# A change to a kernel

A Trainium2 kernel in Tile. Each change is traced through the code before it is run; then its result is given, and at the end why.

## The inputs

From the reference program:

~~~python
kernel_name = 'mk_decoder_preln_d2_seqx_r4_d5b6ad'
~~~

The reference program's inputs, by name, type and shape:

~~~text
x: float32 [4, 512, 256]
ctx_512: float32 [4, 1024, 128]
L0_attn_Wq: float32 [256, 256]
L0_attn_bq: float32 [256]
L0_attn_Wk: float32 [256, 256]
L0_attn_bk: float32 [256]
L0_attn_Wv: float32 [256, 256]
L0_attn_bv: float32 [256]
L0_xattn_Wk: float32 [256, 256]
L0_xattn_bk: float32 [256]
L0_xattn_Wq: float32 [256, 256]
L0_xattn_bq: float32 [256]
L0_xattn_Wv: float32 [256, 256]
L0_xattn_bv: float32 [256]
L0_xattn_Wck: float32 [128, 256]
L0_xattn_bck: float32 [256]
L0_xattn_Wcq: float32 [256, 256]
L0_xattn_bcq: float32 [256]
L0_xattn_Wcv: float32 [128, 256]
L0_xattn_bcv: float32 [256]
L0_xattn_Wp: float32 [256, 256]
L0_xattn_bp: float32 [256]
L0_ffn_weight: float32 [256, 256]
L0_ffn_bias: float32 [256]
L1_attn_W_qkv: float32 [256, 768]
L1_attn_b_qkv: float32 [768]
L1_attn_W_out: float32 [256, 256]
L1_attn_b_out: float32 [256]
L1_attn_w_sur: float32 [256]
L1_attn_b_sur: float32 []
L1_attn_threshold: float32 []
L1_xattn_ln1_g: float32 [256]
L1_xattn_ln1_b: float32 [256]
L1_xattn_ln2_g: float32 [256]
L1_xattn_ln2_b: float32 [256]
L1_xattn_a1_wq: float32 [16, 256, 32]
L1_xattn_a1_wk: float32 [16, 256, 32]
L1_xattn_a1_wv: float32 [16, 256, 32]
L1_xattn_a1_li1_w: float32 [512, 256]
L1_xattn_a1_li1_b: float32 [256]
L1_xattn_a1_lnx_g: float32 [256]
L1_xattn_a1_lnx_b: float32 [256]
L1_xattn_a1_lny_g: float32 [256]
L1_xattn_a1_lny_b: float32 [256]
L1_xattn_a1_ln3_g: float32 [256]
L1_xattn_a1_ln3_b: float32 [256]
L1_xattn_a1_li2_w: float32 [256, 1024]
L1_xattn_a1_li2_b: float32 [1024]
L1_xattn_a1_li3_w: float32 [1024, 256]
L1_xattn_a1_li3_b: float32 [256]
L1_xattn_a2_wq: float32 [16, 256, 32]
L1_xattn_a2_wk: float32 [16, 128, 32]
L1_xattn_a2_wv: float32 [16, 128, 32]
L1_xattn_a2_li1_w: float32 [512, 256]
L1_xattn_a2_li1_b: float32 [256]
L1_xattn_a2_lnx_g: float32 [256]
L1_xattn_a2_lnx_b: float32 [256]
L1_xattn_a2_lny_g: float32 [128]
L1_xattn_a2_lny_b: float32 [128]
L1_xattn_a2_ln3_g: float32 [256]
L1_xattn_a2_ln3_b: float32 [256]
L1_xattn_a2_li2_w: float32 [256, 1024]
L1_xattn_a2_li2_b: float32 [1024]
L1_xattn_a2_li3_w: float32 [1024, 256]
L1_xattn_a2_li3_b: float32 [256]
L1_ffn_Wg: float32 [256, 8]
L1_ffn_bg: float32 [8]
L1_ffn_W1: float32 [8, 256, 1024]
L1_ffn_b1: float32 [8, 1024]
L1_ffn_W2: float32 [8, 1024, 256]
L1_ffn_b2: float32 [8, 256]
~~~

## The kernel

This version passes the check below. Parts that the changes do not touch are left out, as marked.

~~~python
from contextlib import ExitStack
import numpy as np
import concourse.bass as bass
import concourse.tile as tile
from concourse import mybir
from concourse._compat import with_exitstack
from concourse.masks import make_identity
F32 = mybir.dt.float32
I32 = mybir.dt.int32
AF = mybir.ActivationFunctionType
ALU = mybir.AluOpType
AX = mybir.AxisListType
ACT = mybir.EngineType.Activation
P = 128
B, T, C = 4, 512, 256
TC, CC = 1024, 128
NT = T // P
NCT = TC // P
NTILE = B * NT
NEG = -1.0e30
@with_exitstack
def decoder_kernel(ctx: ExitStack, tc: tile.TileContext, a: dict, out: bass.AP):
    nc = tc.nc
    V, G, S, PE = nc.vector, nc.gpsimd, nc.scalar, nc.tensor
    def ts(i, n=P):
        return slice(i * n, (i + 1) * n)
    def mid_bc(ap, n):
        return ap.unsqueeze(1).to_broadcast([ap.shape[0], n, ap.shape[1]])
    def last_bc(ap, n):
        return ap.unsqueeze(len(ap.shape)).to_broadcast([*ap.shape, n])
    def pool(stack, name, bufs):
        return stack.enter_context(tc.tile_pool(name=name, bufs=bufs, reuse_waits="tile"))
    const = pool(ctx, "const", 1)
    small = pool(ctx, "small", 4)
    zpool = pool(ctx, "z", 2)
    psum = ctx.enter_context(tc.tile_pool(name="psum", bufs=2, space=bass.MemoryType.PSUM))
    def ps_sc():
        return psum.tile([P, 2, 512], F32, name="ps_sc", tag="sc")
    def ps_acc():
        return psum.tile([P, 512], F32, name="ps_acc", tag="acc")
    def ps_m():
        return psum.tile([P, 512], F32, name="ps_m", tag="m")
    x = const.tile([P, NTILE, C], F32, name="x", tag="x")
    for b in range(B):
        nc.sync.dma_start(x[:, ts(b, NT), :], a["x"][b].rearrange("(t p) c -> p t c", p=P))
    ident = const.tile([P, P], F32, name="ident", tag="ident")
    make_identity(nc, ident)
    def causal(name, sign):
        t = const.tile([P, P], F32, name=name, tag=name)
        G.memset(t, 0.0)
        G.affine_select(
            out=t, in_=t, pattern=[[-sign, P]], compare_op=ALU.is_ge, fill=NEG, base=0, channel_multiplier=sign
        )
        return t
    cmask, cmaskT = causal("cmask", 1), causal("cmaskT", -1)
    def block_first(hs):
        t = const.tile([P, P], F32, name=f"blk{hs}", tag=f"blk{hs}")
        G.memset(t, 0.0)
        for j in range(P // hs):
            G.memset(t[hs * j : hs * j + 1, hs * j : hs * (j + 1)], 1.0)
        return t
    blk = {32: block_first(32), 64: block_first(64)}
    aug64 = const.tile([P, 1], F32, name="aug64", tag="aug64")
# ... lines 64 to 66 left out
    vaug64 = const.tile([P, 2, 64], F32, name="vaug64", tag="vaug64")
    G.memset(vaug64, 0.0)
    G.memset(vaug64[:, :, 0:1], 1.0)
    def load(pl, name, src, shape, tag=None, eng=None):
        t = pl.tile(shape, F32, name=name, tag=tag or name)
        (eng or nc.sync).dma_start(t, src)
        return t
    def load_bc(pl, name, n):
        t = pl.tile([P, 1, n], F32, name=name, tag=name)
        nc.sync.dma_start(t, a[name].partition_broadcast(P))
        return t.rearrange("p o n -> p (o n)")
    def rows(name):
        return a[name].rearrange("(c p) n -> p c n", p=P)
    def ln_stats(src, n):
        st = small.tile([P, n, 6], F32, name="ln_st", tag="ln_st")
        mv = small.tile([P, n, 2], F32, name="ln_mv", tag="ln_mv")
        for i in range(n):
            V.bn_stats(st[:, i, :], src[:, i, :])
            V.bn_aggr(mv[:, i, :], st[:, i, :])
        ve = small.tile([P, n], F32, name="ln_ve", tag="ln_ve")
        V.tensor_scalar_add(ve, mv[:, :, 1], 1e-5)
        r = small.tile([P, n], F32, name="ln_r", tag="ln_r")
        S.activation(r, ve, AF.Sqrt)
        V.reciprocal(r, r)
        t = small.tile([P, n], F32, name="ln_t", tag="ln_t")
        V.tensor_mul(t, r, r)
        V.tensor_mul(t, t, ve)
        V.tensor_scalar(t, t, -0.5, 1.5, ALU.mult, ALU.add)
        V.tensor_mul(r, r, t)
        return mv, r
    def ln(src, n=NT, c=C, dst=None):
        mv, r = ln_stats(src, n)
        z = zpool.tile([P, n, c], F32, name="ln_z", tag="ln_z") if dst is None else dst
        for i in range(n):
            V.tensor_scalar(z[:, i, :], src[:, i, :], mv[:, i, 0:1], r[:, i : i + 1], ALU.subtract, ALU.mult)
        return z
    def to_T(z, evac, nch=2):
        for c in range(nch):
            ps = ps_m()
            for t in range(NT):
                PE.transpose(ps[:, ts(t)], z[:, t, ts(c)], ident)
            evac(c, ps)
    def copy_T(z, dst):
        to_T(z, lambda c, ps: (S.copy if c % 2 else V.tensor_copy)(dst[:, c, :], ps))
    def add_to(dst, ps):
        V.tensor_add(dst, ps, dst)
    def attention(wk, ptp, qT, kT, v, nkt, mode, scale, hs, dst):
        nh_ = P // hs
        halves = nkt * P // 512
        mx = small.tile([P, NT, nh_, halves], F32, name="mx", tag=f"mx{hs}_{halves}")
        for qt in range(NT):
            for pr in range(nh_ // 2):
                for hf in range(halves):
                    ps = ps_sc()
                    n = (qt + 1) * P if mode == "causal" else 512
                    for jj in range(2):
                        r = ts(2 * pr + jj, hs)
                        PE.matmul(
                            ps[:, jj, 0:n], qT[r, ts(qt)], kT[r, hf * 512 : hf * 512 + n], start=True, stop=True
                        )
                    if mode == "causal":
                        V.tensor_add(ps[:, :, ts(qt)], ps[:, :, ts(qt)], mid_bc(cmask, 2))
                    V.tensor_reduce(mx[:, qt, ts(pr, 2), hf], ps[:, :, 0:n], AX.X, ALU.max)
        nm = wk.tile([P, NT, P], F32, name="nm", tag="nm")
        G.memset(nm, 0.0)
        V.tensor_reduce(
            nm.rearrange("p t (j s) -> p t j s", s=hs)[:, :, :, 0], mx, AX.X, ALU.max, negate=True
        )
        ps = ps_m()
        for qt in range(NT):
            PE.transpose(ps[:, ts(qt)], nm[:, qt, :], ident)
        qa = wk.tile([P, T], F32, name="qa", tag="qa")
        V.tensor_add(qa, ps, qT)
        acc = ps_acc()
        for kt in range(nkt):
            c0 = kt * P if mode == "causal" else 0
            last = kt == nkt - 1
            for pr in range(nh_ // 2):
# ... lines 145 to 150 left out
                pt = ptp.tile([P, 2, T], F32, name="pt", tag="pt")
                S.activation(pt[:, :, c0:], ps[:, :, c0:], AF.Exp, scale=scale)
                if mode == "anti":
                    diag = pt[:, :, ts(kt)]
                    ptm = ptp.tile([P, 2, P], F32, name="ptm", tag="ptm")
# ... lines 156 to 175 left out
        o = wk.tile([P, T], F32, name="o", tag="o")
        S.copy(o, acc)
        ps = ps_m()
        PE.matmul(ps, blk[hs], o, start=True, stop=True)
        r = wk.tile([P, T], F32, name="r", tag="r")
        V.reciprocal(r, ps)
        G.tensor_mul(dst, o, r)
    def proj_T(dst, w, src, cols, nch, bias=None):
        for h in range(src.shape[-1] // 512):
            ps = ps_m()
            for c in range(nch):
                PE.matmul(ps, w[:, c, cols], src[:, c, ts(h, 512)], start=c == 0, stop=c == nch - 1)
            if bias is None:
                S.copy(dst[:, ts(h, 512)], ps)
            else:
                S.activation(dst[:, ts(h, 512)], ps, AF.Identity, bias=bias)
    def proj_v(dst, w, src, cols, nch, bias):
        for h in range(src.shape[-1] // 512):
            ps = ps_m()
            for t in range(4):
                for c in range(nch):
                    PE.matmul(
                        ps[:, ts(t)], src[:, c, ts(4 * h + t)], w[:, c, cols], start=c == 0, stop=c == nch - 1
                    )
            V.tensor_add(dst[:, ts(h, 4), :], ps.rearrange("p (t n) -> p t n", n=P), mid_bc(bias, 4))
    def l0_attn(w1, bc1):
        with ExitStack() as st:
            wk = pool(st, "l1", 2)
            for b in range(B):
                xb = x[:, ts(b, NT), :]
                hT = wk.tile([P, 2, T], F32, name="hT", tag="hT")
                copy_T(ln(xb), hT)
                qkT = wk.tile([P, 4, T], F32, name="qkT", tag="qkT")
                k3 = wk.tile([P, NT, C], F32, name="k3", tag="k3")
                for t in range(NT):
                    ps = ps_acc()
                    for c in range(2):
                        PE.matmul(ps, hT[:, c, ts(t)], w1[:, c, 0:512], start=c == 0, stop=c == 1)
                    qk = wk.tile([P, 2, C], F32, name="qk", tag="qk")
                    V.tensor_add(qk, ps.rearrange("p (h n) -> p h n", n=C), bc1[:, 0:512].rearrange("p (h n) -> p h n", n=C))
                    nmx = small.tile([P, 2], F32, name="nmx", tag="nmx")
                    V.tensor_reduce(nmx, qk, AX.X, ALU.max, negate=True)
                    sm = small.tile([P, 2], F32, name="sm", tag="sm")
                    for h in range(2):
                        S.activation(qk[:, h, :], qk[:, h, :], AF.Exp, bias=nmx[:, h : h + 1], accum_out=sm[:, h : h + 1])
                    V.reciprocal(sm, sm)
                    for h in range(2):
                        V.tensor_scalar_mul(qk[:, h, :], qk[:, h, :], sm[:, h : h + 1])
                    ps = ps_m()
                    for c in range(2):
                        PE.matmul(ps[:, 0:C], hT[:, c, ts(t)], w1[:, c, 512:768], start=c == 0, stop=c == 1)
                    vb = wk.tile([P, C], F32, name="vb", tag="vb")
                    V.tensor_add(vb, ps[:, 0:C], bc1[:, 512:768])
                    G.tensor_mul(k3[:, t, :], vb, qk[:, 1, :])
                    ps = ps_m()
                    for h in range(2):
                        for c in range(2):
                            PE.transpose(ps[:, ts(2 * h + c)], qk[:, h, ts(c)], ident)
                    S.copy(qkT[:, :, ts(t)], ps.rearrange("p (h n) -> p h n", n=P))
                klT = wk.tile([P, 2, 64], F32, name="klT", tag="klT")
                for c in range(2):
                    V.tensor_reduce(
                        klT[:, c, :], qkT[:, 2 + c, :].rearrange("p (l s) -> p l s", s=8), AX.X, ALU.add
                    )
                V.tensor_scalar_mul(klT, klT, 0.125)
                ps = ps_m()
                for t in range(NT):
                    for c in range(2):
                        PE.matmul(ps[:, ts(t, 64)], qkT[:, 2 + c, ts(t)], klT[:, c, :], start=c == 0, stop=c == 1)
                k2 = wk.tile([P, NT, 64], F32, name="k2", tag="k2")
                V.tensor_copy(k2, ps[:, 0:256].rearrange("p (t n) -> p t n", n=64))
                ps = ps_m()
                for t in range(NT):
                    PE.matmul(ps[0:64, 0:C], k2[:, t, :], k3[:, t, :], start=t == 0, stop=t == NT - 1)
                md = wk.tile([64, C], F32, name="md", tag="md")
                V.tensor_copy(md, ps[0:64, 0:C])
                ps = ps_m()
                for c in range(2):
                    PE.matmul(ps[0:64, :], klT[:, c, :], qkT[:, c, :], start=c == 0, stop=c == 1)
                k1 = wk.tile([64, T], F32, name="k1", tag="k1")
                S.copy(k1, ps[0:64, :])
                for t in range(NT):
                    ps = ps_m()
                    PE.matmul(ps[:, 0:C], k1[:, ts(t)], md, start=True, stop=True)
                    add_to(xb[:, t, :], ps[:, 0:C])
    def context_T(ctxT, cnT, pvc):
        with ExitStack() as st:
            cp = pool(st, "ctx", 2)
            for b in range(B):
                for h in range(2):
                    ct = cp.tile([P, NT, CC], F32, name="ct", tag="ct")
                    nc.sync.dma_start(ct, a["ctx"][b, ts(h, 512), :].rearrange("(t p) c -> p t c", p=P))
                    raw, nrm = ctxT[:, b, 0, ts(h, 512)], cnT[:, b, 0, ts(h, 512)]
                    to_T(ct, lambda c, ps: S.copy(raw, ps), nch=1)
                    to_T(
                        ln(ct, c=CC),
                        lambda c, ps: V.tensor_scalar(nrm, ps, pvc[:, 0:1], pvc[:, 1:2], ALU.mult, ALU.add),
                        nch=1,
                    )
    def l0_xattn(w, wc, wp, bq, bc2, ctxT):
        with ExitStack() as st:
            wk = pool(st, "l2", 2)
            ptp = pool(st, "l2p", 3)
            yp = pool(st, "l2y", 1)
            for b in range(B):
                xb = x[:, ts(b, NT), :]
                cb = ctxT[:, b, :, :]
                hT = wk.tile([P, 2, T], F32, name="hT", tag="hT")
                copy_T(ln(xb), hT)
                G.tensor_add(xb, xb, mid_bc(bc2[:, 1024:1280], NT))
                yT = yp.tile([P, 4, T], F32, name="yT", tag="yT")
                for g in range(4):
                    cols = ts(g)
                    qT = wk.tile([P, T], F32, name="qT", tag="qT")
                    kT = wk.tile([P, T], F32, name="kT", tag="kT")
                    v = wk.tile([P, NT, P], F32, name="v", tag="v")
                    proj_T(qT, w["q"], hT, cols, 2, bq[:, g : g + 1])
                    proj_T(kT, w["k"], hT, cols, 2, bq[:, 4 + g : 5 + g])
                    proj_v(v, w["v"], hT, cols, 2, bc2[:, g * P : (g + 1) * P])
                    qcT = wk.tile([P, T], F32, name="qcT", tag="qcT")
                    kcT = wk.tile([P, TC], F32, name="kcT", tag="kcT")
                    vc = wk.tile([P, NCT, P], F32, name="vc", tag="vc")
                    proj_T(qcT, w["cq"], hT, cols, 2, bq[:, 8 + g : 9 + g])
                    proj_T(kcT, wc["ck"], cb, cols, 1, bq[:, 12 + g : 13 + g])
                    proj_v(vc, wc["cv"], cb, cols, 1, bc2[:, 512 + g * P : 512 + (g + 1) * P])
                    yc = wk.tile([P, T], F32, name="yc", tag="yc")
                    attention(wk, ptp, qT, kT, v, NT, "causal", 0.25, 32, yT[:, g, :])
                    attention(wk, ptp, qcT, kcT, vc, NCT, "full", 0.25, 32, yc)
                    G.tensor_add(yT[:, g, :], yT[:, g, :], yc)
                for t in range(NT):
                    ps = ps_m()
                    for g in range(4):
                        PE.matmul(ps[:, 0:C], yT[:, g, ts(t)], wp[:, g, :], start=g == 0, stop=g == 3)
                    add_to(xb[:, t, :], ps[:, 0:C])
    def quantise(wk, z, n, name):
        nb = n * 8
        zb = z.rearrange("p t (k s) -> p (t k) s", s=32)
        def big(nm):
            return wk.tile([P, nb, 32], F32, name=nm, tag=f"{name}_{nm}")
        sc = wk.tile([P, nb], F32, name="sc", tag=f"{name}_sc")
        V.tensor_reduce(sc, zb, AX.X, ALU.max, apply_absolute_value=True)
        V.tensor_scalar(sc, sc, 1.0 / 7.5, 1e-30, ALU.mult, ALU.max)
        rs = wk.tile([P, nb], F32, name="rs", tag=f"{name}_rs")
        V.reciprocal(rs, sc)
        v = big("v")
        V.tensor_mul(v, zb, last_bc(rs, 32))
        V.tensor_scalar(v, v, -7.5, 7.5, ALU.max, ALU.min)
        s = big("s")
        t = big("t")
        G.tensor_mul(t, v, v)
        V.tensor_scalar(s, t, 4.0, 1.0, ALU.is_ge, ALU.add)
        V.tensor_scalar(t, t, 16.0, 2.0, ALU.is_ge, ALU.mult)
        G.tensor_add(s, s, t)
        V.tensor_scalar_mul(t, s, 1.5 * 2.0**20)
        r = big("r")
        G.tensor_add(r, v, t)
        G.tensor_sub(r, r, t)
        G.tensor_sub(v, r, v)
        V.scalar_tensor_tensor(t, s, 0.0625, v, ALU.mult, ALU.is_le)
        V.scalar_tensor_tensor(t, t, 0.125, s, ALU.mult, ALU.mult)
        G.tensor_sub(r, r, t)
        G.tensor_mul(r, r, last_bc(sc, 32))
        return r.rearrange("p (t k) s -> p t (k s)", k=8)
    def l0_ffn(wn, bc3):
        with ExitStack() as st:
            wk = pool(st, "l3", 2)
            one = pool(st, "l3w", 1)
            wd = quantise(one, wn, 2, "w")
            wT = one.tile([P, 2, C], F32, name="wT", tag="wT")
            for c in range(2):
                ps = ps_m()
                for o in range(2):
                    PE.transpose(ps[:, ts(o)], wd[:, o, ts(c)], ident)
                V.tensor_copy(wT[:, c, :], ps[:, 0:C])
            for b in range(B):
                xb = x[:, ts(b, NT), :]
                xd = quantise(wk, ln(xb), NT, "x")
                hT = wk.tile([P, 2, T], F32, name="hT", tag="hT")
                copy_T(xd, hT)
                G.tensor_add(xb, xb, mid_bc(bc3, NT))
                for t in range(NT):
                    ps = ps_m()
                    for c in range(2):
                        PE.matmul(ps[:, 0:C], hT[:, c, ts(t)], wT[:, c, :], start=c == 0, stop=c == 1)
                    add_to(xb[:, t, :], ps[:, 0:C])
    def l1_attn(wqkv, wo, bc4):
        with ExitStack() as st:
# ... lines 363 to 365 left out
            bpos = one.tile([P, 1], F32, name="bpos", tag="bpos")
            bneg = one.tile([P, 1], F32, name="bneg", tag="bneg")
            hb = one.tile([P, 1], F32, name="hb", tag="hb")
# ... lines 369 to 371 left out
            thr = bc4[:, 1281:1282]
            def horner(dst, m, coef):
                V.tensor_scalar_mul(dst, m, coef[0])
                for c in coef[1:]:
                    V.scalar_tensor_tensor(dst, dst, c, m, ALU.add, ALU.mult)
                V.tensor_scalar_add(dst, dst, 1.0)
            def stage_qkv(b):
                xb = x[:, ts(b, NT), :]
                z = ln(xb)
                hT = wk.tile([P, 2, T], F32, name="hT", tag="hT")
                copy_T(z, hT)
                G.tensor_add(xb, xb, mid_bc(bc4[:, 768:1024], NT))
                spk = wk.tile([P, NT], F32, name="spk", tag="spk")
# ... lines 385 to 389 left out
                qk = one.tile([P, NT, 32, 16], F32, name="qk", tag="qk")
                v = wk.tile([P, NT, C], F32, name="v", tag="v")
                mk = wk.tile([P, NT, 32], F32, name="mk", tag="mk")
                for t in range(NT):
# ... lines 394 to 402 left out
                    sq = one.tile([P, 32, 16], F32, name="sq", tag="sq")
# ... lines 404 to 407 left out
                def sm_tile(nm):
                    return one.tile([P, NT * 32], F32, name=nm, tag=nm)
# ... lines 410 to 424 left out
                mi = wk.tile([P, NT * 32], I32, name="mi", tag="mi")
# ... lines 426 to 435 left out
                qT = one.tile([P, 4, T], F32, name="qT4", tag="qT4")
                kT = one.tile([P, 4, T], F32, name="kT4", tag="kT4")
                for t in range(NT):
                    hy = one.tile([P, 32, 32], F32, name="hy", tag="hy")
# ... lines 440 to 449 left out
            def stage_dist(u, qt, hh):
                n = (qt + 1) * P
                s = wk.tile([P, 8, T], F32, name="s", tag="s")
                for gg in range(2):
                    g = 2 * hh + gg
                    for pr in range(2):
# ... lines 456 to 459 left out
                        mh = wk.tile([P, 2, T], F32, name="mh", tag="mh")
                        V.tensor_scalar_max(mh[:, :, 0:n], ps[:, :, 0:n], 0.5 + 2.0**-24)
                        sp = wk.tile([P, 2, T], F32, name="sp", tag="sp")
# ... lines 463 to 467 left out
            def stage_out(u, qt, hh, s, y):
# ... lines 469 to 477 left out
                lm = small.tile([P, 8], F32, name="lm", tag="lm")
# ... lines 479 to 481 left out
                sm = small.tile([P, 8], F32, name="sm8", tag="sm8")
# ... lines 483 to 488 left out
                for gg in range(2):
                    pt = one.tile([P, NT, 4, P], F32, name="ptT", tag="ptT")
# ... lines 491 to 506 left out
                if hh == 1:
# ... lines 508 to 511 left out
                    yT = wk.tile([P, 2, P], F32, name="yT", tag="yT")
# ... lines 513 to 517 left out
            with tc.manual_schedule(engines={ACT}):
                pending = None
                for b in range(B):
# ... lines 521 to 524 left out
                    for qt in range(NT):
                        y = wk.tile([P, 16, 16], F32, name="y", tag="y")
# ... lines 527 to 531 left out
                stage_out(*pending)
    def affine(dst, src, g, b):
        G.tensor_mul(dst, src, mid_bc(g, NT))
        G.tensor_add(dst, dst, mid_bc(b, NT))
    def l1_xattn(cnT):
        with ExitStack() as st:
# ... lines 538 to 543 left out
            def weights(pfx, nk):
                w = {}
                w["q"] = load(one, "wq", rows(f"{pfx}_wq"), [P, 2, 1024], eng=nc.sync)
                w["k"] = load(one, "wk", rows(f"{pfx}_wk"), [P, nk, 1024], tag="wk", eng=nc.sync)
                w["v"] = load(one, "wv", rows(f"{pfx}_wv"), [P, nk, 1024], tag="wv", eng=nc.sync)
                w["li1"] = load(one, "li1", rows(f"{pfx}_li1"), [P, 8, C], eng=nc.sync)
                w["li2"] = load(one, "li2", rows(f"{pfx}_li2"), [P, 2, 1024], eng=nc.sync)
                w["li3"] = load(one, "li3", rows(f"{pfx}_li3"), [P, 8, C], eng=nc.sync)
                return w
            def mha(w, pv, x1, b, cross, bl1, bl3):
                xnT = wk.tile([P, 2, T], F32, name="xnT", tag="xnT")
                ynT = None if cross else xp.tile([P, 2, T], F32, name="ynT", tag="ynT")
                def evac(c, ps):
                    V.tensor_scalar(xnT[:, c, :], ps, pv[:, c : c + 1], pv[:, 2 + c : 3 + c], ALU.mult, ALU.add)
                    if not cross:
                        V.tensor_scalar(ynT[:, c, :], ps, pv[:, 4 + c : 5 + c], pv[:, 6 + c : 7 + c], ALU.mult, ALU.add)
                to_T(ln(x1), evac)
                kv, nkc, nkt = (cnT[:, b, :, :], 1, NCT) if cross else (ynT, 2, NT)
                yT = xp.tile([P, 8, T], F32, name="yT5", tag="wide")
                for g in range(8):
                    qT = wk.tile([P, T], F32, name="qT", tag="qT")
                    kT = wk.tile([P, nkt * P], F32, name="kT", tag="kT")
                    v = wk.tile([P, nkt, P], F32, name="v", tag="v")
# ... lines 567 to 570 left out
                xo = xp.tile([P, NT, C], F32, name="xo", tag="xo")
# ... lines 572 to 577 left out
                nT = wk.tile([P, 2, T], F32, name="nT", tag="xnT")
                def evac3(c, ps):
                    V.tensor_scalar(nT[:, c, :], ps, pv[:, 8 + c : 9 + c], pv[:, 10 + c : 11 + c], ALU.mult, ALU.add)
# ... lines 581 to 583 left out
                hT = xp.tile([P, 8, T], F32, name="hT5", tag="wide")
# ... lines 585 to 594 left out
            x1 = xp.tile([P, NTILE, C], F32, name="x1", tag="x1")
# ... lines 596 to 607 left out
    def l1_ffn():
        with ExitStack() as st:
# ... lines 610 to 616 left out
            iw = one.tile([P, 8], F32, name="iw", tag="iw")
            for e in range(8):
                G.memset(iw[:, e : e + 1], float(8 - e))
            hT = one.tile([P, B, 2, T], F32, name="hT6", tag="hT6")
            cw = one.tile([P, NTILE, 8], F32, name="cw", tag="cw")
            def gate(b):
# ... lines 623 to 628 left out
                def t8(nm):
                    return small.tile([P, NT, 8], F32, name=nm, tag=nm)
                def t1(nm):
                    return small.tile([P, NT], F32, name=nm, tag=nm)
# ... lines 633 to 641 left out
                def top(m, o):
                    V.tensor_reduce(m, p, AX.X, ALU.max)
                    V.tensor_tensor(o, p, last_bc(m, 8), ALU.is_equal)
                    V.tensor_mul(o, o, mid_bc(iw, NT))
                    V.tensor_reduce(mc, o, AX.X, ALU.max)
                    V.tensor_tensor(o, o, last_bc(mc, 8), ALU.is_equal)
# ... lines 648 to 659 left out
                for t in range(NT):
                    PE.transpose(ps[0:8, ts(t)], cw[:, b * NT + t, :], ident)
                cT = small.tile([8, T], F32, name="cT", tag="cT")
                V.tensor_copy(cT, ps[0:8, :])
                for t in range(NT):
                    ps = ps_m()
                    PE.matmul(ps[:, 0:C], cT[:, ts(t)], b2, start=True, stop=True)
                    add_to(xb[:, t, :], ps[:, 0:C])
            for e in range(8):
                w1 = load(wp, "w1", a["w1"][e].rearrange("(c p) n -> p c n", p=P), [P, 2, 1024])
                w2 = load(wp, "w2", a["w2"][e].rearrange("(c p) n -> p c n", p=P), [P, 8, C])
                for b in range(B):
                    if e == 0:
                        gate(b)
                    hid = hp.tile([P, 8, T], F32, name="hid", tag="hid")
                    for f in range(8):
                        ps = ps_acc()
                        for c in range(2):
                            PE.matmul(ps, w1[:, c, ts(f)], hT[:, b, c, :], start=c == 0, stop=c == 1)
                        S.activation(hid[:, f, :], ps, AF.Gelu_apprx_tanh, bias=b1[:, e * 8 + f : e * 8 + f + 1])
                    for t in range(NT):
                        i = b * NT + t
                        ps = ps_m()
                        for f in range(8):
                            PE.matmul(ps[:, 0:C], hid[:, f, ts(t)], w2[:, f, :], start=f == 0, stop=f == 7)
                        V.scalar_tensor_tensor(
                            x[:, i, :], ps[:, 0:C], cw[:, i, e : e + 1], x[:, i, :], ALU.mult, ALU.add
                        )
                        if e == 7:
                            nc.sync.dma_start(out[b, ts(t), :], x[:, i, :])
    late = pool(ctx, "late", 1)
    cnT = late.tile([P, B, 1, TC], F32, name="cnT", tag="cnT")
    pvc = load(const, "pvc", a["pvc"], [P, 2])
    with ExitStack() as mid:
        mp = pool(mid, "mid", 1)
        with ExitStack() as early:
            wp = pool(early, "early", 1)
            w1 = load(wp, "w1", rows("l0_w"), [P, 2, 768])
            bc1 = load_bc(wp, "bc1", 768)
            w = {n: load(wp, f"w2{n}", rows(f"l0x_{n}"), [P, 2, 512], eng=nc.scalar) for n in ("q", "k", "v", "cq")}
            wc = {n: load(wp, f"w2{n}", rows(f"l0x_{n}"), [P, 1, 512], eng=nc.scalar) for n in ("ck", "cv")}
            wo0 = load(wp, "w2p", rows("l0x_p"), [P, 4, C], eng=nc.scalar)
            bq = load(wp, "bq", a["bq"], [P, 16], eng=nc.scalar)
            bc2 = load_bc(wp, "bc2", 1280)
            wn = load(mp, "w3", rows("l0f_w"), [P, 2, C])
            bc3 = load_bc(mp, "bc3", C)
            wqkv = load(mp, "w4", rows("l1_wqkv"), [P, 2, 768])
            wo1 = load(mp, "w4o", rows("l1_wo"), [P, 2, C])
            bc4 = load_bc(mp, "bc4", 1282)
            ctxT = wp.tile([P, B, 1, TC], F32, name="ctxT", tag="ctxT")
            l0_attn(w1, bc1)
            context_T(ctxT, cnT, pvc)
            l0_xattn(w, wc, wo0, bq, bc2, ctxT)
        l0_ffn(wn, bc3)
        l1_attn(wqkv, wo1, bc4)
    l1_xattn(cnT)
    l1_ffn()
def _cols(w, heads, block):
    n = w.shape[0]
    w = w.reshape(n, heads, -1)
    o = np.zeros((n, heads, block), w.dtype)
    o[:, :, 1 : 1 + w.shape[2]] = w
    return o.reshape(n, heads * block)
def _rows(w, heads, block):
    return np.ascontiguousarray(_cols(np.ascontiguousarray(w.T), heads, block).T)
def _bias(b, heads, block, first):
    o = _cols(b[None, :], heads, block).reshape(heads, block)
    o[:, 0] = first
    return o.reshape(-1)
def _per_partition(v):
    return v.reshape(-1, P).T
def _arrays(i):
    i = {k: np.asarray(v) for k, v in i.items()}
    d = {"x": i["x"], "ctx": i["ctx_512"]}
    d["l0_w"] = np.concatenate([i[f"L0_attn_W{n}"] for n in "qkv"], 1)
    d["bc1"] = np.concatenate([i[f"L0_attn_b{n}"] for n in "qkv"])
    for n in ("q", "k", "v", "cq", "ck", "cv"):
        d[f"l0x_{n}"] = _cols(i[f"L0_xattn_W{n}"], 16, 32)
    d["l0x_p"] = _rows(i["L0_xattn_Wp"], 16, 32)
    d["bq"] = np.concatenate(
        [_per_partition(_bias(i[f"L0_xattn_b{n}"], 16, 32, f)) for n, f in (("q", 0), ("k", 1), ("cq", 0), ("ck", 1))], 1
    )
    d["bc2"] = np.concatenate([_bias(i[f"L0_xattn_b{n}"], 16, 32, 1) for n in ("v", "cv")] + [i["L0_xattn_bp"]])
    d["l0f_w"], d["bc3"] = i["L0_ffn_weight"], i["L0_ffn_bias"]
    d["l1_wqkv"], d["l1_wo"] = i["L1_attn_W_qkv"], i["L1_attn_W_out"]
    d["bc4"] = np.concatenate(
        [i[f"L1_attn_{n}"].reshape(-1) for n in ("b_qkv", "b_out", "w_sur", "b_sur", "threshold")]
    )
    pv = []
    for p in ("a1", "a2"):
        for n in ("wq", "wk", "wv"):
            w = i[f"L1_xattn_{p}_{n}"]
            d[f"{p}_{n}"] = _cols(np.ascontiguousarray(w.transpose(1, 0, 2)).reshape(w.shape[1], -1), 16, 64)
        d[f"{p}_li1"] = _rows(i[f"L1_xattn_{p}_li1_w"], 16, 64)
        d[f"{p}_li2"], d[f"{p}_li3"] = i[f"L1_xattn_{p}_li2_w"], i[f"L1_xattn_{p}_li3_w"]
        for n in ("lnx_g", "lnx_b", "lny_g", "lny_b", "ln3_g", "ln3_b", "li2_b"):
            v = _per_partition(i[f"L1_xattn_{p}_{n}"])
            if n.startswith("lny") and v.shape[1] == 1:
                v = np.concatenate([v, v], 1)
            pv.append(v)
    d["pv5"] = np.concatenate([*pv, np.zeros((P, 4), np.float32)], 1)
    d["pvc"] = np.concatenate([_per_partition(i[f"L1_xattn_a2_lny_{n}"]) for n in "gb"], 1)
    names = ["ln1_g", "ln1_b", "ln2_g", "ln2_b", "a1_li1_b", "a1_li3_b", "a2_li1_b", "a2_li3_b"]
    d["bc5"] = np.concatenate([i[f"L1_xattn_{n}"] for n in names])
    d["wg"], d["bg"] = i["L1_ffn_Wg"], i["L1_ffn_bg"]
    d["w1"], d["w2"], d["b2"] = i["L1_ffn_W1"], i["L1_ffn_W2"], i["L1_ffn_b2"]
    d["b1"] = _per_partition(i["L1_ffn_b1"].reshape(-1))
    for n in ("bc1", "bc2", "bc3", "bc4", "bc5", "bg"):
        d[n] = d[n].reshape(1, -1)
    return {k: np.ascontiguousarray(v) for k, v in d.items()}
def kernel(**inputs):
    import concourse.bacc as bacc
    from concourse.bass_utils import run_bass_kernel_spmd
    nc = bacc.Bacc("TRN2", target_bir_lowering=False, num_devices=1)
    arrays = {f"in_{k}": v for k, v in _arrays(inputs).items()}
    args = {
        k[3:]: nc.dram_tensor(k, v.shape, mybir.dt.from_np(v.dtype), kind="ExternalInput").ap() for k, v in arrays.items()
    }
    out = nc.dram_tensor("out_0", (B, T, C), F32, kind="ExternalOutput").ap()
# ... lines 779 to 783 left out
~~~

## The check

Each version is built for the chip and then run in the instruction-level simulator with its race detector on. The run must end, and the outputs must be finite and agree with the reference within bounds. A version can fail by a data race, a semaphore race, a deadlock, NaN or inf, wrong values, a read of memory that it has not written, or a refusal by the build. The simulator fills memory that was never written with NaN and refuses most reads of bytes that still belong to an earlier tile. Tile gives a tile its slot at its first write; tiles of one tag take their slots in the order in which the code first writes them, while other ready work may be reordered; a deadlock over slots is found when the kernel is built.

## Change 1, to the kernel above

~~~diff
--- before.py
+++ after.py
@@ -1,4 +1,6 @@
+from collections import deque
 from contextlib import ExitStack
+from types import SimpleNamespace
 import numpy as np
 import concourse.bass as bass
 import concourse.tile as tile
@@ -33,13 +35,22 @@
     const = pool(ctx, "const", 1)
     small = pool(ctx, "small", 4)
     zpool = pool(ctx, "z", 2)
-    psum = ctx.enter_context(tc.tile_pool(name="psum", bufs=2, space=bass.MemoryType.PSUM))
+    banks = {}
+    def psum_pairs(stack):
+        banks["p"] = stack.enter_context(tc.tile_pool(name="psum", bufs=2, space=bass.MemoryType.PSUM))
+    def psum_ring(stack):
+        banks["s"] = stack.enter_context(tc.tile_pool(name="ring", bufs=7, space=bass.MemoryType.PSUM))
+        banks["a"] = stack.enter_context(tc.tile_pool(name="gather", bufs=1, space=bass.MemoryType.PSUM))
     def ps_sc():
-        return psum.tile([P, 2, 512], F32, name="ps_sc", tag="sc")
+        return banks["p"].tile([P, 2, 512], F32, name="ps_sc", tag="sc")
     def ps_acc():
-        return psum.tile([P, 512], F32, name="ps_acc", tag="acc")
+        return banks["p"].tile([P, 512], F32, name="ps_acc", tag="acc")
     def ps_m():
-        return psum.tile([P, 512], F32, name="ps_m", tag="m")
+        return banks["p"].tile([P, 512], F32, name="ps_m", tag="m")
+    def ring():
+        return banks["s"].tile([P, 512], F32, name="ps_s", tag="s")
+    def gather():
+        return banks["a"].tile([P, 512], F32, name="ps_g", tag="g")
     x = const.tile([P, NTILE, C], F32, name="x", tag="x")
     for b in range(B):
         nc.sync.dma_start(x[:, ts(b, NT), :], a["x"][b].rearrange("(t p) c -> p t c", p=P))
@@ -100,6 +111,25 @@
         for i in range(n):
             V.tensor_scalar(z[:, i, :], src[:, i, :], mv[:, i, 0:1], r[:, i : i + 1], ALU.subtract, ALU.mult)
         return z
+    mhalf = const.tile([P, NT], F32, name="mhalf", tag="mhalf")
+    G.memset(mhalf, -0.5)
+    def ln_pow(src, n, c, z):
+        st = small.tile([P, n, 6], F32, name="ln_st", tag="ln_st")
+        mv = small.tile([P, n, 2], F32, name="ln_mv", tag="ln_mv")
+        for i in range(n):
+            V.bn_stats(st[:, i, :], src[:, i, :])
+            V.bn_aggr(mv[:, i, :], st[:, i, :])
+        ve = small.tile([P, n], F32, name="ln_ve", tag="ln_ve")
+        V.tensor_scalar_add(ve, mv[:, :, 1], 1e-5)
+        r = small.tile([P, n], F32, name="ln_r", tag="ln_r")
+        G.tensor_tensor(r, ve, mhalf[:, 0:n], ALU.pow)
+        t = small.tile([P, n], F32, name="ln_t", tag="ln_t")
+        V.tensor_mul(t, r, r)
+        V.tensor_mul(t, t, ve)
+        V.tensor_scalar(t, t, -0.5, 1.5, ALU.mult, ALU.add)
+        V.tensor_mul(r, r, t)
+        for i in range(n):
+            V.tensor_scalar(z[:, i, :], src[:, i, :], mv[:, i, 0:1], r[:, i : i + 1], ALU.subtract, ALU.mult)
     def to_T(z, evac, nch=2):
         for c in range(nch):
             ps = ps_m()
@@ -272,41 +302,239 @@
                         lambda c, ps: V.tensor_scalar(nrm, ps, pvc[:, 0:1], pvc[:, 1:2], ALU.mult, ALU.add),
                         nch=1,
                     )
+    class Stream:
+        def __init__(self, jobs, lead, ptp, wk, one, qap, nms):
+            self.jobs, self.lead, self.ptp, self.wk, self.one, self.qap, self.nms = jobs, lead, ptp, wk, one, qap, nms
+            self.later = {}
+            self.t = 0
+        def after(self, steps, fn):
+            self.later.setdefault(self.t + steps, []).append(fn)
+        def d_tile(self, u, i, j):
+            if u.causal:
+                qt, hf = NT - 1 - i, 0
+                n = (qt + 1) * P
+            else:
+                qt, hf, n = i // u.halves, i % u.halves, 512
+            r = ts(j, 32)
+            ps = ring()
+            PE.matmul(ps[:, 0:n], u.qT[r, ts(qt)], u.kT[r, hf * 512 : hf * 512 + n], start=True, stop=True)
+            m = u.mx[:, qt, j, hf : hf + 1]
+            if u.causal:
+                junk = self.one.tile([P, T], F32, name="junk", tag="junk")
+                V.tensor_tensor_reduce(junk[:, 0:n], ps[:, 0:n], self.dmask[:, T - n : T], 1.0, NEG, ALU.add, ALU.max, m)
+            else:
+                V.tensor_reduce(m, ps[:, 0:n], AX.X, ALU.max)
+        def a_tile(self, u, i, j):
+            r = ts(j, 32)
+            c0 = i * P if u.causal else 0
+            ps = ring()
+            PE.matmul(ps[:, c0:], u.kT[r, ts(i)], u.qa[r, c0:], start=True, stop=True)
+            S.activation(u.pt[:, j, c0:], ps[:, c0:], AF.Exp, scale=u.scale)
+        def begin(self, u):
+            u.mx = small.tile([P, NT, 4, u.halves], F32, name="mx", tag=f"mx{u.halves}")
+        def maxima(self, u):
+            nm = self.nms[u.n % len(self.nms)]
+            nv = nm.rearrange("p t (j s) -> p t j s", s=32)[:, :, :, 0]
+            V.tensor_reduce(nv, u.mx, AX.X, ALU.max, negate=True)
+            def place():
+                ps = ring()
+                for qt in range(NT):
+                    PE.transpose(ps[:, ts(qt)], nm[:, qt, :], ident)
+                u.qa = self.qap.tile([P, T], F32, name="qa", tag="qa")
+                V.tensor_add(u.qa, ps, u.qT)
+            self.after(1, place)
+        def outputs(self, u, i, pt, acc):
+            c0 = i * P if u.causal else 0
+            for j in range(4):
+                PE.matmul(acc[ts(j, 32), c0:], u.v(i, j), pt[:, j, c0:], start=i == 0, stop=i == u.nkt - 1)
+            if i == u.nkt - 1:
+                o = self.wk.tile([P, T], F32, name="o", tag="o")
+                S.copy(o, acc)
+                self.after(1, lambda: u.done(o))
+        def run(self):
+            d_items, a_items = [], []
+            for n, u in enumerate(self.jobs):
+                u.n = n
+                u.first_d = len(d_items)
+                d_items += [(u, i) for i in range(NT * u.halves)]
+                a_items += [(u, i) for i in range(u.nkt)]
+            work = sorted(((u.first_d + dl, n, k, f) for n, u in enumerate(self.jobs) for k, (dl, f) in enumerate(u.prep)), key=lambda e: e[:3])
+            work = deque(work)
+            acc = None
+            prev = None
+            steps = len(a_items) + self.lead
+            for t in range(steps + 2):
+                self.t = t
+                while work and work[0][0] <= t:
+                    work.popleft()[3]()
+                d = d_items[t] if t < len(d_items) else None
+                a = a_items[t - self.lead] if 0 <= t - self.lead < len(a_items) else None
+                if d and d[1] == 0:
+                    self.begin(d[0])
+                if a:
+                    a[0].pt = self.ptp.tile([P, 4, T], F32, name="pt", tag="pt")
+                    pt = a[0].pt
+                for half in range(2):
+                    for k in range(2):
+                        if d:
+                            self.d_tile(*d, 2 * half + k)
+                        if a:
+                            self.a_tile(*a, 2 * (1 - half) + k)
+                    if half == 0:
+                        if prev:
+                            u, i, p = prev
+                            if i == 0:
+                                acc = gather()
+                            self.outputs(u, i, p, acc)
+                            prev = None
+                if a:
+                    u, i = a
+                    if u.causal:
+                        dg = pt[:, :, ts(i)]
+                        G.affine_select(
+                            out=dg, in_=dg, pattern=[[0, 4], [1, P]], compare_op=ALU.is_ge, fill=0.0, base=0,
+                            channel_multiplier=-1,
+                        )
+                    prev = (u, i, pt)
+                if d and d[1] == NT * d[0].halves - 1:
+                    self.maxima(d[0])
+                if t in self.later:
+                    for f in self.later.pop(t):
+                        f()
+                elif work and work[0][0] <= t + 64:
+                    work.popleft()[3]()
+            while self.later:
+                self.t = min(self.later)
+                for f in self.later.pop(self.t):
+                    f()
     def l0_xattn(w, wc, wp, bq, bc2, ctxT):
         with ExitStack() as st:
+            psum_ring(st)
             wk = pool(st, "l2", 2)
-            ptp = pool(st, "l2p", 3)
-            yp = pool(st, "l2y", 1)
+            kcp = pool(st, "l2kc", 3)
+            ksp = pool(st, "l2ks", 5)
+            qp = pool(st, "l2q", 3)
+            qap = pool(st, "l2qa", 4)
+            ptp = pool(st, "l2p", 2)
+            one = pool(st, "l2y", 1)
+            nms = [one.tile([P, NT, P], F32, name=f"nm{i}", tag=f"nm{i}") for i in range(2)]
+            vs = one.tile([P, NT, 512], F32, name="vs", tag="vs")
+            vcs = one.tile([P, NCT, 512], F32, name="vc", tag="vc")
+            for m in nms:
+                G.memset(m, 0.0)
+            for v in (vcs, vs):
+                G.memset(v, 0.0)
+                G.memset(v.rearrange("p t (h s) -> p t h s", s=32)[:, :, :, 0:1], 1.0)
+            bv, bcv, bp = bc2[:, 0:256], bc2[:, 256:512], bc2[:, 512:768]
+            dmask = one.tile([P, T], F32, name="dmask", tag="dmask")
+            G.memset(dmask[:, 0 : T - P], 0.0)
+            V.tensor_copy(dmask[:, T - P :], cmask)
+            jobs = []
+            def batch(b):
+                xb = x[:, ts(b, NT), :]
+                cb = ctxT[:, b, 0, :]
+                e = SimpleNamespace()
+                def norm():
+                    e.z = zpool.tile([P, NT, C], F32, name="ln_z", tag="ln_z")
+                    ln_pow(xb, NT, C, e.z)
+                    e.hT = wk.tile([P, 2, T], F32, name="hT", tag="hT")
+                    e.y = wk.tile([P, NT, C], F32, name="y", tag="y")
+                def flip(c):
+                    ps = ring()
+                    for t in range(NT):
+                        PE.transpose(ps[:, ts(t)], e.z[:, t, ts(c)], ident)
+                    (S.copy if c else V.tensor_copy)(e.hT[:, c, :], ps)
+                    if c:
+                        G.tensor_add(xb, xb, mid_bc(bp, NT))
+                def feats(u, nm, wt, src, cols, nch, bias, h, n):
+                    if h == 0:
+                        pl = qp if nm == "qT" else kcp if n == TC else ksp
+                        setattr(u, nm, pl.tile([P, n], F32, name=nm, tag=nm))
+                    ps = ring()
+                    for c in range(nch):
+                        PE.matmul(ps, wt[:, c, cols], src()[:, c, ts(h, 512)], start=c == 0, stop=c == nch - 1)
+                    S.activation(getattr(u, nm)[:, ts(h, 512)], ps, AF.Identity, bias=bias)
+                def values(dst, wt, src, nch, bias, t2):
+                    ps = ring()
+                    for t in range(2):
+                        for c in range(nch):
+                            PE.matmul(
+                                ps[:, ts(t, 256)], src()[:, c, ts(2 * t2 + t)], wt[:, c, :], start=c == 0,
+                                stop=c == nch - 1,
+                            )
+                    V.tensor_add(
+                        dst[:, ts(t2, 2), :].rearrange("p t (h s) -> p t h s", s=32)[:, :, :, 1:17],
+                        ps.rearrange("p (t h d) -> p t h d", t=2, d=16),
+                        bias.rearrange("p (h d) -> p h d", d=16).unsqueeze(1).to_broadcast([P, 2, 16, 16]),
+                    )
+                ysum = []
+                def finish(g, cross, o):
+                    ps = ring()
+                    for qt in range(NT):
+                        PE.transpose(ps[:, ts(qt)], o[:, ts(qt)], ident)
+                    pv = ps.rearrange("p (t j s) -> p t j s", t=NT, s=32)
+                    rs = small.tile([P, NT, 4], F32, name="rs", tag="rs")
+                    V.reciprocal(rs, pv[:, :, :, 0])
+                    yg = e.y[:, :, ts(g, 64)].rearrange("p t (j d) -> p t j d", d=16)
+                    if cross:
+                        V.tensor_mul(yg, pv[:, :, :, 1:17], last_bc(rs, 16))
+                        return
+                    y2 = one.tile([P, NT, 4, 16], F32, name="y2", tag="y2")
+                    V.tensor_mul(y2, pv[:, :, :, 1:17], last_bc(rs, 16))
+                    G.tensor_add(yg, yg, y2)
+                    if g == 3:
+                        s.after(2, lambda: project(0))
+                        s.after(3, lambda: project(1))
+                        for t in range(NT):
+                            s.after(5 + t, lambda t=t: project(2 + t))
+                def project(k):
+                    ps = ring()
+                    if k < 2:
+                        if k == 0:
+                            e.yT = one.tile([P, 2, T], F32, name="yT", tag="yT")
+                        for t in range(NT):
+                            PE.transpose(ps[:, ts(t)], e.y[:, t, ts(k)], ident)
+                        (S.copy if k else V.tensor_copy)(e.yT[:, k, :], ps)
+                    else:
+                        t = k - 2
+                        for c in range(2):
+                            PE.matmul(ps[:, 0:C], e.yT[:, c, ts(t)], wp[:, c, :], start=c == 0, stop=c == 1)
+                        add_to(xb[:, t, :], ps[:, 0:C])
+                hT = lambda: e.hT
+                ct = lambda: cb.unsqueeze(1)
+                for cross in (True, False):
+                    for g in range(4):
+                        u = SimpleNamespace(prep=[], causal=not cross, halves=2 if cross else 1, scale=0.25)
+                        u.nkt = NCT if cross else NT
+                        vt = vcs if cross else vs
+                        u.v = lambda i, j, vt=vt, g=g: vt[:, i, g * P + 32 * j : g * P + 32 * (j + 1)]
+                        u.done = lambda o, g=g, cross=cross: finish(g, cross, o)
+                        add = lambda dl, f, u=u: u.prep.append((dl, f))
+                        cols = ts(g)
+                        if cross:
+                            for h in range(2):
+                                add(-2 - (g == 0), lambda u=u, h=h, g=g, cols=cols: feats(u, "kT", wc["ck"], ct, cols, 1, bq[:, 12 + g : 13 + g], h, TC))
+                            if g == 0:
+                                add(-8, norm)
+                                add(-6, lambda: flip(0))
+                                add(-5, lambda: flip(1))
+                            add(-1, lambda u=u, g=g, cols=cols: feats(u, "qT", w["cq"], hT, cols, 2, bq[:, 8 + g : 9 + g], 0, T))
+                            if g == 0:
+                                for t2 in range(4):
+                                    add(5 + t2, lambda t2=t2, vt=vt: values(vt, wc["cv"], ct, 1, bcv, t2))
+                        else:
+                            add(-2, lambda u=u, g=g, cols=cols: feats(u, "kT", w["k"], hT, cols, 2, bq[:, 4 + g : 5 + g], 0, T))
+                            add(-1, lambda u=u, g=g, cols=cols: feats(u, "qT", w["q"], hT, cols, 2, bq[:, g : g + 1], 0, T))
+                            if g == 0:
+                                for t2 in range(2):
+                                    add(6 + t2, lambda t2=t2, vt=vt: values(vt, w["v"], hT, 2, bv, t2))
+                        jobs.append(u)
             for b in range(B):
-                xb = x[:, ts(b, NT), :]
-                cb = ctxT[:, b, :, :]
-                hT = wk.tile([P, 2, T], F32, name="hT", tag="hT")
-                copy_T(ln(xb), hT)
-                G.tensor_add(xb, xb, mid_bc(bc2[:, 1024:1280], NT))
-                yT = yp.tile([P, 4, T], F32, name="yT", tag="yT")
-                for g in range(4):
-                    cols = ts(g)
-                    qT = wk.tile([P, T], F32, name="qT", tag="qT")
-                    kT = wk.tile([P, T], F32, name="kT", tag="kT")
-                    v = wk.tile([P, NT, P], F32, name="v", tag="v")
-                    proj_T(qT, w["q"], hT, cols, 2, bq[:, g : g + 1])
-                    proj_T(kT, w["k"], hT, cols, 2, bq[:, 4 + g : 5 + g])
-                    proj_v(v, w["v"], hT, cols, 2, bc2[:, g * P : (g + 1) * P])
-                    qcT = wk.tile([P, T], F32, name="qcT", tag="qcT")
-                    kcT = wk.tile([P, TC], F32, name="kcT", tag="kcT")
-                    vc = wk.tile([P, NCT, P], F32, name="vc", tag="vc")
-                    proj_T(qcT, w["cq"], hT, cols, 2, bq[:, 8 + g : 9 + g])
-                    proj_T(kcT, wc["ck"], cb, cols, 1, bq[:, 12 + g : 13 + g])
-                    proj_v(vc, wc["cv"], cb, cols, 1, bc2[:, 512 + g * P : 512 + (g + 1) * P])
-                    yc = wk.tile([P, T], F32, name="yc", tag="yc")
-                    attention(wk, ptp, qT, kT, v, NT, "causal", 0.25, 32, yT[:, g, :])
-                    attention(wk, ptp, qcT, kcT, vc, NCT, "full", 0.25, 32, yc)
-                    G.tensor_add(yT[:, g, :], yT[:, g, :], yc)
-                for t in range(NT):
-                    ps = ps_m()
-                    for g in range(4):
-                        PE.matmul(ps[:, 0:C], yT[:, g, ts(t)], wp[:, g, :], start=g == 0, stop=g == 3)
-                    add_to(xb[:, t, :], ps[:, 0:C])
+                batch(b)
+            s = Stream(jobs, 10, ptp, wk, one, qap, nms)
+            s.dmask = dmask
+            with tc.manual_schedule():
+                s.run()
     def quantise(wk, z, n, name):
         nb = n * 8
         zb = z.rearrange("p t (k s) -> p (t k) s", s=32)
@@ -694,22 +922,29 @@
         mp = pool(mid, "mid", 1)
         with ExitStack() as early:
             wp = pool(early, "early", 1)
-            w1 = load(wp, "w1", rows("l0_w"), [P, 2, 768])
-            bc1 = load_bc(wp, "bc1", 768)
-            w = {n: load(wp, f"w2{n}", rows(f"l0x_{n}"), [P, 2, 512], eng=nc.scalar) for n in ("q", "k", "v", "cq")}
-            wc = {n: load(wp, f"w2{n}", rows(f"l0x_{n}"), [P, 1, 512], eng=nc.scalar) for n in ("ck", "cv")}
-            wo0 = load(wp, "w2p", rows("l0x_p"), [P, 4, C], eng=nc.scalar)
+            first = ExitStack()
+            ctxT = wp.tile([P, B, 1, TC], F32, name="ctxT", tag="ctxT")
+            fp = pool(first, "first", 1)
+            w1 = load(fp, "w1", rows("l0_w"), [P, 2, 768])
+            bc1 = load_bc(fp, "bc1", 768)
+            w = {n: load(wp, f"w2{n}", rows(f"l0x_{n}"), [P, 2, 512], eng=nc.scalar) for n in ("q", "k", "cq")}
+            w["v"] = load(wp, "w2v", rows("l0x_v"), [P, 2, C], eng=nc.scalar)
+            wc = {n: load(wp, f"w2{n}", rows(f"l0x_{n}"), [P, 1, m], eng=nc.scalar) for n, m in (("ck", 512), ("cv", C))}
+            wo0 = load(wp, "w2p", rows("l0x_p"), [P, 2, C], eng=nc.scalar)
             bq = load(wp, "bq", a["bq"], [P, 16], eng=nc.scalar)
-            bc2 = load_bc(wp, "bc2", 1280)
+            bc2 = load_bc(wp, "bc2", 768)
             wn = load(mp, "w3", rows("l0f_w"), [P, 2, C])
             bc3 = load_bc(mp, "bc3", C)
-            wqkv = load(mp, "w4", rows("l1_wqkv"), [P, 2, 768])
-            wo1 = load(mp, "w4o", rows("l1_wo"), [P, 2, C])
-            bc4 = load_bc(mp, "bc4", 1282)
-            ctxT = wp.tile([P, B, 1, TC], F32, name="ctxT", tag="ctxT")
-            l0_attn(w1, bc1)
-            context_T(ctxT, cnT, pvc)
+            with first as st:
+                psum_pairs(st)
+                l0_attn(w1, bc1)
+                context_T(ctxT, cnT, pvc)
             l0_xattn(w, wc, wo0, bq, bc2, ctxT)
+        psum_pairs(ctx)
+        mp = pool(mid, "mid2", 1)
+        wqkv = load(mp, "w4", rows("l1_wqkv"), [P, 2, 768])
+        wo1 = load(mp, "w4o", rows("l1_wo"), [P, 2, C])
+        bc4 = load_bc(mp, "bc4", 1282)
         l0_ffn(wn, bc3)
         l1_attn(wqkv, wo1, bc4)
     l1_xattn(cnT)
@@ -733,13 +968,14 @@
     d = {"x": i["x"], "ctx": i["ctx_512"]}
     d["l0_w"] = np.concatenate([i[f"L0_attn_W{n}"] for n in "qkv"], 1)
     d["bc1"] = np.concatenate([i[f"L0_attn_b{n}"] for n in "qkv"])
-    for n in ("q", "k", "v", "cq", "ck", "cv"):
+    for n in ("q", "k", "cq", "ck"):
         d[f"l0x_{n}"] = _cols(i[f"L0_xattn_W{n}"], 16, 32)
-    d["l0x_p"] = _rows(i["L0_xattn_Wp"], 16, 32)
+    for n in ("v", "cv", "p"):
+        d[f"l0x_{n}"] = i[f"L0_xattn_W{n}"]
     d["bq"] = np.concatenate(
         [_per_partition(_bias(i[f"L0_xattn_b{n}"], 16, 32, f)) for n, f in (("q", 0), ("k", 1), ("cq", 0), ("ck", 1))], 1
     )
-    d["bc2"] = np.concatenate([_bias(i[f"L0_xattn_b{n}"], 16, 32, 1) for n in ("v", "cv")] + [i["L0_xattn_bp"]])
+    d["bc2"] = np.concatenate([i[f"L0_xattn_b{n}"] for n in ("v", "cv", "p")])
     d["l0f_w"], d["bc3"] = i["L0_ffn_weight"], i["L0_ffn_bias"]
     d["l1_wqkv"], d["l1_wo"] = i["L1_attn_W_qkv"], i["L1_attn_W_out"]
     d["bc4"] = np.concatenate(
~~~

### Trace

1. Diff, hunk by hunk.
- Imports: `deque`, `SimpleNamespace`.
- PSUM: `psum_pairs` (tags sc, acc, m, two buffers each), `psum_ring` (7 banks, tag s), gather (1 bank, tag g).
- `mhalf` and `ln_pow`, with a GpSimd `ALU.pow`.
- `Stream`: distance tiles, exp tiles, maxima, outputs, and a step loop with `work` and `later`.
- `l0_xattn`: pools kcp 3, ksp 5, qp 3, qap 4, ptp 2, wk 2; persistent `nms`, `vs`, `vcs`, `dmask`; whole-batch value tiles; `tc.manual_schedule()` around `s.run()`.
- Driver: pool `first` holds w1 and bc1; `mid2` loads after early closes; `psum_pairs(ctx)` is reopened.
- Host: v, cv and p unpadded, bc2 is 768 wide.

2. PSUM banks. Pairs: 2×(2+1+1) = 8. The first stack closes before the ring opens: 7+1 = 8. The ring closes at the end of `l0_xattn`, before `psum_pairs(ctx)`. `ps[:, 0:512]` F32 is 2 KiB, one bank. It fits.

3. `ln_pow`. `mhalf` is memset to -0.5 before use, shape [P,4], and n=4. `r` and `ve` are SBUF, so GpSimd touches no PSUM. One Newton step follows, as in `ln_stats`. Whether `pow` is legal on GpSimd the Trainium skill does not say; nothing printed refutes it.

4. Host shapes. v and cv are 256 wide and match `[P, 2, C]` and `[P, 1, C]`. p is 256×256, `[P, 2, C]`. bc2 = 3×256 = 768, sliced 0:256, 256:512, 512:768. They agree.

5. Distance tile masks. Causal qt=3: n=512, `dmask[:, 0:512]`, three zero blocks then `cmask`. qt=0: n=128, `dmask[:, 384:512]` = `cmask`. The output is q by k and `cmask` keeps p-k>=0. Only one tensor input of `tensor_tensor_reduce` is in PSUM, which the Trainium skill's PSUM page requires of VectorE. Closed.

6. Exp tile and output. kT row 32j is 1 by the bias and qa row 32j is -max, since qT has 0 there. The diagonal select keeps q-k>=0. In `outputs`, four heads open groups in one bank, but in quadrants 0, 32, 64, 96. Does one `start` clear another's bits? The Trainium skill's PSUM page gives clearing per bank × quadrant, so no. Causal i=0 has c0=0 and covers all columns. Row-tiled K=32 matmuls each have their own ring bank. Closed.

7. Values. `ps` holds two 256-column groups in one bank, the first finished before the second starts. The destination view is [P,2,16,16], matching source and bias. Columns 0 and 17..31 come from the memsets. Closed.

8. Step counts. Cross jobs take 8 distance steps and 8 exp steps, causal jobs 4 and 4; a batch is 48 steps. `lead` is 10, so job0's exp steps are t=10..17 and job1's t=18..25. The `kcp` budget of 3 has to match when kT tiles are first written and last read. Last read of job0's kT is `u.kT[r, ts(i)]` in `a_tile` at t=17.

9. When are the preparations issued? There are two exits: `while work and work[0][0] <= t`, and at the end of a step `elif work and work[0][0] <= t + 64`. The second lets one item run up to 64 steps early. Sorted head of `work` for batch 0: norm -8, flip0 -6, flip1 -5, kT0 twice at -3, qT0 -1, then v0 5, v1 6, kT1 6, kT1 6, v2 7, qT1 7, v3 8, kT2 14, kT2 14, qT2 15, kT3 22, kT3 22, qT3 23, kTc0 30, qTc0 31.

10. By hand:
- t=0: the first six are issued, then v0 at the end.
- t=1 v1; t=2, 3 kT1; t=4 v2; t=5 qT1; t=6 v3; t=7 kT2 h0. At t=7 `maxima` files `place` for t=8.
- t=8: `t in self.later`, so place runs and nothing is popped.
- t=9 kT2 h1; t=10 qT2; t=11 kT3 h0 (22 <= 75 holds).

11. Slots at t=11. kcp has 3 slots, held by kT0, kT1, kT2. kT3 is the fourth tile of tag kT in kcp, and its first write is `S.activation(getattr(u, nm)[:, ts(h, 512)], ...)`. Is any slot releasable? kT0 is still to be read at t=12..17 (i=2..7); kT1 and kT2 later still. None is free.

12. Can ScalarE pass that write? All of `s.run()` is under `tc.manual_schedule()` without an engine list, so written order holds on every engine. The exps of t=12..17, `S.activation(u.pt[:, j, c0:], ...)`, come after kT3's write on ScalarE, whose queue the Trainium skill gives as strict FIFO. Can TensorE alone finish kT0's reads? t=12..17 needs 24 exp tiles from the ring of 7, each freed only by its exp. kT3's own ring tile also stays held. So the kT3 write waits for a_tile at t=17, that waits for ring banks, those wait for exps, and they wait behind the kT3 write. That is a cycle.

13. Would the due dates alone avoid it? kT3 is due at 22, after 17, so the pool sizes match the due dates but not the run-ahead. No other guard limits the pop to free slots.

14. A second instance: qp has 3 slots. qTc0, the fifth qT, pops at t=15 (t=12 kT3 h1, t=13 qT3, t=14 kTc0). It needs qT1's slot, but qT1 is last read by job1's `place` at t=16 (`V.tensor_add(u.qa, ps, u.qT)`), which is issued afterwards. The same kind of wait on a later instruction, so it does not hang on kcp alone.

15. Remaining places. hT and z have two slots, and batch 1's norm pops near t=25 into the second one. SBUF is well filled, but the `small` tags in the gate are partly left out, so the total cannot be formed. The two `psum_pairs` scopes do not overlap in time. The `reuse_waits="tile"` argument changes no order of first writes.

16. Weighing: steps 11 and 12 give a slot wait on instructions placed later in the fixed order, already in batch 0, on every schedule. The arithmetic of steps 3 to 7 closes, and space stays an unformed residual risk. Forecast: the build should report a deadlock over the kT slots of `l2kc`.

Verdict before the run: it deadlocks (chance of passing: 5 in 100).

### Result

The version deadlocked.

~~~text
DeadlockException: Deadlock detected!
Tile kT_1504 (needed by I-1507, InstActivation from kernel.py::456) is waiting for a slot of tag 'kT' (without tag= or offset=, a tile's tag is its name) of pool 'l2kc' (bufs=3); all of that tag's slots are held by kT_1267, kT_1324, kT_1405.
Tile ps_s_1547 (needed by I-1548, InstMatmult from kernel.py::320) is waiting for a slot of tag 's' of pool 'ring' (bufs=7); all of that tag's slots are held by ps_s_1505, ps_s_1512, ps_s_1518, ps_s_1528, ps_s_1534, ps_s_1537, ps_s_1544.
If the tiles on a line above must be live at the same time, raise bufs= for their tag or give some of them another tag.
  line 1015, in kernel: with tile.TileContext(nc) as tc:
~~~

## Trying a fix

Steps 9 to 13 found it: kT_1504 is the fourth cross key tile, issued at t=11 by `t + 64`; kT_1267, kT_1324 and kT_1405 hold `l2kc`. ps_s_1547 waits behind seven held ring banks. The window must end before 22 - 17 = 5 steps; step 14's qp case needs at most 6.

~~~diff
--- before.py
+++ after.py
@@ -402,5 +402,5 @@
                     for f in self.later.pop(t):
                         f()
-                elif work and work[0][0] <= t + 64:
+                elif work and work[0][0] <= t + 4:
                     work.popleft()[3]()
             while self.later:
~~~

kT3 now issues at t=18 or later, after the read at t=17. The tightest qT, due at 39, issues from t=35, after `place` at t=32. Batch 1's `vcs` writes, due from 53, start no earlier than t=49, after the reads at t=42. Causal keys, hT and qa also fit. The risks left are faults the deadlock hid: `ALU.pow` on GpSimd and accuracy. Together they weigh less than the closed arithmetic. Chance of passing: 80 in 100.

The patched version passed the check.

The run confirms that the window of 4 clears the wait; the version was not run on a chip. The patch cures the fault and gives up most of the run-ahead. "The window must end before 22 - 17 = 5 steps" is false: 5 also fits, since the pop follows `a_tile` within t=17. "step 14's qp case needs at most 6" is false: a step that runs `place` pops nothing ahead of its due step, so qTc0 allows 15, and the tightest qT, due at 39, allows 7.

## Why change 1 failed

The rule is slot arithmetic in the code plus the fixed order under `tc.manual_schedule()`: a tile's first write waits for the last read of the tile whose slot it takes, and where that read in turn needs work placed behind the waiting write on its engine, the wait never ends. Before the change no preparation ran ahead: the projections of each head group were written after the previous group's `attention` calls, and so after the reads that free their slots.

On a chip. The build stops while the instructions are being ordered, so no program exists and nothing reaches a chip.

The trace in hindsight. The forecast was right, and steps 10 to 12 decided it: the pops up to t=11, the three held slots and the 24 exp tiles of t=12 to 17 all recount.

Step 14 is false in "The same kind of wait on a later instruction", as said of qTc0; its conclusion that kcp is not the only place holds, but through the next qT. qTc0 does pop at t=15 before job 1's `place` at t=16, but that add runs on VectorE and needs no blocked exp. Ring tiles held then are one for qTc0 and four for exps; distance tiles free on VectorE, so `place` gets a bank and qT1 is freed (not run). The next one, qTc1, would pop at t=18 and need qT2's slot, which job 2's `place` reads only at t=24; the exps of t=19 on would stand behind its activation and use up the ring, so that one would close a cycle of its own (counted, not run). The patched version starts qTc0 at t=27 and qTc1 at t=31 at the earliest.

To carry over. When a fixed-order loop issues preparations ahead of their due step, compare the earliest step of each tile's first write with the last read of the tile whose slot it takes. Then check whether that read needs anything queued behind the write on its own engine, or only another engine with banks to spare.
